# A change to a kernel

A Trainium2 kernel in raw Bass. Each change is traced through the code before it is run; then its result is given, and at the end why.

## The inputs

From the reference program:

~~~python
kernel_name = 'mk_decoder_preln_d2_seqx_r8_8f3ab1'
~~~

The reference program's inputs, by name, type and shape:

~~~text
x: float32 [32, 128, 128]
ctx_1024: float32 [32, 77, 128]
L0_attn_W_attn: float32 [128, 384]
L0_attn_b_attn: float32 [384]
L0_attn_W_proj: float32 [128, 128]
L0_attn_b_proj: float32 [128]
L0_xattn_ln1_w: float32 [128]
L0_xattn_ln1_b: float32 [128]
L0_xattn_ln2_w: float32 [128]
L0_xattn_ln2_b: float32 [128]
L0_xattn_Wq: float32 [128, 1024]
L0_xattn_Wkv: float32 [128, 2048]
L0_xattn_Wo: float32 [1024, 128]
L0_ffn_w_gate: float32 [384, 128]
L0_ffn_w_up: float32 [384, 128]
L0_ffn_w_down: float32 [128, 384]
L1_attn_w_qkv: float32 [384, 128]
L1_attn_w_out: float32 [128, 128]
L1_attn_b_out: float32 [128]
L1_xattn_Wq: float32 [128, 128]
L1_xattn_bq: float32 [128]
L1_xattn_Wkv: float32 [128, 256]
L1_xattn_bkv: float32 [256]
L1_xattn_Wproj: float32 [128, 128]
L1_xattn_bproj: float32 [128]
L1_ffn_gate_w: float32 [64, 128]
L1_ffn_gate_bias: float32 [64]
L1_ffn_eg_w: float32 [64, 64, 128]
L1_ffn_eu_w: float32 [64, 64, 128]
L1_ffn_ed_w: float32 [64, 128, 64]
L1_ffn_sg_w: float32 [128, 128]
L1_ffn_su_w: float32 [128, 128]
L1_ffn_sd_w: float32 [128, 128]
~~~

## The kernel

This version passes the check below. Parts that the changes do not touch are left out, as marked.

~~~python
from contextlib import ExitStack
import concourse.bass as bass
import numpy as np
from concourse import mybir
F32 = mybir.dt.float32
BF16 = mybir.dt.bfloat16
F32R = mybir.dt.float32r
I16 = mybir.dt.int16
I32 = mybir.dt.int32
U16 = mybir.dt.uint16
ALU = mybir.AluOpType
ACT = mybir.ActivationFunctionType
AX = mybir.AxisListType
B, T, C, L = 32, 128, 128, 77
H, D = 16, 8
HC, NC = 4, 4
XH, XD = 16, 64
XC = XH // 2
EPS = 1e-5
MASKED = -1e30
class Names:
    pass
def wait(engine, semaphore, value):
    if isinstance(semaphore, Count):
        semaphore, value = semaphore.semaphore, value + semaphore.before
    if not isinstance(value, int) or value > 0:
        engine.wait_ge(semaphore, value)
def exists(b):
    return not isinstance(b, int) or 0 <= b < B
def tok(t, b):
    if isinstance(b, int):
        return t[:, b * 128:(b + 1) * 128]
    return t[:, bass.ds(b * 128, 128)]
def one(t, b, p=128):
    if isinstance(b, int):
        return t[0:p, b:b + 1]
    return t[0:p, bass.ds(b, 1)]
class Attention:
    def __init__(self, keys, cross, paired, first_value, split_weights, measures_context, causal, mask, wq, wk, wv, wo, bq, bk, bv, base):
        self.keys, self.cross, self.first_value, self.split_weights = keys, cross, first_value, split_weights
        self.paired, self.ahead = paired, 8 if paired else 6
        self.measures_context, self.causal, self.mask = measures_context, causal, mask
        self.columns = keys + keys % 2
        self.wq, self.wk, self.wv, self.wo = wq, wk, wv, wo
        self.bq, self.bk, self.bv, self.base = bq, bk, bv, base
# ... lines 46 to 51 stand in the diff
        return self.q_pack[:, b % SLOTS, c, :]
    def keys_of_heads(self, b, c):
        if self.paired:
            return self.k_diag[:, b // 2 % RING, :, c, self.columns * (b % 2):self.columns * (b % 2 + 1)]
# ... lines 56 to 61 stand in the diff
        return self.q_pack[DATA:128, b % SLOTS, :, :]
    def wait_loaded(self, engine, b):
        if self.paired:
            wait(engine, self.s.loaded[b // 2 % SLOTS], 80 * (b // 2 // SLOTS) + 80)
        else:
            wait(engine, self.s.loaded[b % SLOTS], 80 * (b // SLOTS) + 80)
class Count:
    def __init__(self, semaphore, before):
        self.semaphore, self.before = semaphore, before
class AttentionSemaphores:
    NAMES = ("normed", "based", "transposed", "inputs_t", "keyed", "queries", "keys", "query_lows", "key_lows",
             "packed", "valued", "values", "widened", "scores", "maxed", "max_t", "max_s",
             "scores_t", "exped", "selected", "weighted", "sums_s", "sums_t", "recips", "heads_out", "heads_t", "heads_s",
             "projected_out", "updated", "measured", "loaded0", "loaded1", "loaded2", "loaded3")
    def __init__(self, sem, stage):
        def count(name, total):
            return Count(sem[name], stage * total)
        self.normed = count("normed", B)
        self.based = count("based", B)
        self.transposed = count("transposed", B)
        self.inputs_t = count("inputs_t", B)
        self.keyed = count("keyed", B)
        self.queries = count("queries", B)
        self.keys = count("keys", B)
        self.query_lows = count("query_lows", B)
        self.key_lows = count("key_lows", B)
        self.packed = count("packed", 48 * B)
        self.loaded = [Count(sem[f"loaded{k}"], (0, 20 * B, 30 * B)[stage]) for k in range(SLOTS)]
        self.valued = count("valued", B)
        self.values = count("values", B)
        self.widened = count("widened", B)
        self.scores = count("scores", NC * B)
        self.maxed = count("maxed", NC * B)
        self.max_t = count("max_t", B)
        self.max_s = count("max_s", B)
        self.scores_t = count("scores_t", NC * B)
        self.exped = count("exped", NC * B)
        self.selected = Count(sem["selected"], (0, NC * B, 2 * NC * B)[stage])
        self.weighted = count("weighted", NC * B)
        self.sums_s = count("sums_s", B)
        self.sums_t = count("sums_t", B)
        self.recips = count("recips", B)
        self.heads_out = count("heads_out", B)
        self.heads_t = count("heads_t", B)
        self.heads_s = count("heads_s", B)
        self.projected_out = count("projected_out", B)
        self.updated = count("updated", B)
# ... lines 109 to 114 stand in the diff
ROWS = 32
FED = PARTS * PART
DATA = HC * FED
SUM = D
def place(a, b):
    if not isinstance(b, int) or 0 <= b < B:
        return a, b
    if b >= B and a.later is not None:
        return a.later, b - B
    if b < 0 and a.earlier is not None:
        return a.earlier, b + B
    return None
def over_sequences(body):
    for b in range(B):
        body(b, b % SLOTS)
def two(t, q):
    if isinstance(q, int):
        return t[:, q * 128:q * 128 + 256]
    return t[:, bass.ds(q * 128, 256)]
def save_rows(engine, m, a, places, v):
    for src, rows, part in places:
        view = src[:] if src in (m.q_lo, m.k_lo) else src[:].bitcast(F32)
        engine.dma_start(rows[v, :, PART * part:PART * part + PART].rearrange("j r c t -> (r c) j t"),
                         view[:, 0:rows.shape[-1]]).then_inc(a.s.packed.semaphore, 16)
def load_rows(engine, a, b):
    s, u, v = a.s, b % SLOTS, b // 2 % 2
    wait(engine, s.packed, 96 * (b // 2) + 96)
    wait(engine, s.scores_t, NC * (b - SLOTS) + NC)
    at = 128 * (b % 2)
    engine.dma_start(a.q_pack[0:DATA, u, :, :].bitcast(F32),
                     a.q_rows[v].rearrange("j r c t -> (j r) c t")[:, :, at:at + 128]).then_inc(s.loaded[u].semaphore, 16)
    for j in range(HC):
        engine.dma_start(a.k_diag[FED * j:FED * j + FED, u, j, :, :].bitcast(F32),
                         a.k_rows[v, j, :, :, at:at + a.columns]).then_inc(s.loaded[u].semaphore, 16)
def attention_tensor(pe, nc, m, a, tail=None, in_gap=None):
    def transpose_inputs(a, q, v, maxima_before):
        s = a.s
        wait(pe, s.normed, q + 2)
        wait(pe, s.values, q)
        wait(pe, s.max_s, maxima_before)
        for k in range(2):
            last = nc.tensor.transpose(m.front[:, 128 * k:128 * k + 128], m.xn[:, k, :], m.ident[:])
        if a.cross:
            wait(pe, s.keys, q)
# ... lines 159 to 162 left out
    def ask(a, q):
        wait(pe, a.s.inputs_t, q + 2)
        wait(pe, a.s.keys, q)
        nc.tensor.matmul(m.asked[:, 0:256], a.wq, m.xt[:], start=True, stop=True)
    def key(a, q):
        n = 2 * a.columns
        nc.tensor.matmul(m.asked[:, 256:256 + n], a.wk, m.ct[:, 0:n] if a.cross else m.xt[:], start=True, stop=True)\
            .then_inc(a.s.keyed.semaphore, 2)
    def value(a, q, maxima_before):
        wait(pe, a.s.values, q)
        wait(pe, a.s.max_s, maxima_before)
        kv_t = m.ct if a.cross else m.xt
        if a.first_value:
            for k in range(2):
                nc.tensor.matmul(m.front[:, 128 + k:129 + k], a.wv, m.xt[:, 128 * k:128 * k + 1],
                                 start=True, stop=True)
        for k in range(2):
            last = nc.tensor.matmul(m.front[0:a.keys, 256 + 128 * k:384 + 128 * k],
                                    kv_t[:, a.columns * k:a.columns * k + a.keys], a.wv, start=True, stop=True)
        last.then_inc(a.s.valued.semaphore, 2)
    def scores(a, b, u, c):
        s, j = a.s, NC * b + c
        if c == 0:
            a.wait_loaded(pe, b)
        wait(pe, s.maxed, j - 1)
        bank = m.score[c % 2][:, 0:HC * a.columns]
        if a.mask is not None:
            nc.tensor.matmul(bank, m.ident_b[:], a.mask(c), start=True, stop=False)
        nc.tensor.matmul(bank.rearrange("p (h k) -> p h k", h=HC), a.queries(b, c)[0:DATA], a.keys_of_heads(b, c)[0:DATA],
                         start=a.mask is None, stop=True)\
            .then_inc(s.scores.semaphore, 1)
    def transpose_maxima(a, b, values_before):
        wait(pe, a.s.maxed, NC * b + NC)
        wait(pe, a.s.values, values_before)
        nc.tensor.matmul(m.front[DATA:128, 0:128], m.nmx[:, b % 2].rearrange("p h k c -> p (h k c)").bitcast(F32), m.ident[:],
                         start=True, stop=True)\
            .then_inc(a.s.max_t.semaphore, 1)
    def scores_t(a, b, u, c):
        s, j = a.s, NC * b + c
        if c == 0:
            wait(pe, s.max_s, b + 1)
        wait(pe, s.exped, j - 1)
        bank = m.flip[c % 2]
        for h in range(HC):
            last = nc.tensor.matmul(bank[0:a.keys, 128 * h:128 * h + 128], a.keys_of_head(b, c, h),
                                    a.queries(b, c), start=True, stop=True)
        last.then_inc(s.scores_t.semaphore, 1)
    def weigh(a, b, u, c):
        s, j = a.s, NC * b + c
        wait(pe, s.selected if a.causal else s.exped, j + 1)
        if c == 0:
            wait(pe, s.sums_s, b)
# ... lines 215 to 221 stand in the diff
        wait(pe, a.s.sums_s, b + 1)
        wait(pe, a.s.updated, b)
        for c in range(NC):
            last = nc.tensor.transpose(m.back[:, 128 * c:128 * c + 128], m.ys[:, 128 * c:128 * c + 128], m.ident[:])
        last.then_inc(a.s.sums_t.semaphore, 1)
    def transpose_heads(a, b):
        wait(pe, a.s.heads_out, b + 1)
        nc.tensor.transpose(m.back[:, 0:128], m.o[:], m.ident[:]).then_inc(a.s.heads_t.semaphore, 1)
    def project_out(a, b):
        wait(pe, a.s.heads_s, b + 1)
        nc.tensor.matmul(m.back[:, 128:256], m.ot[:], a.wo, start=True, stop=True).then_inc(a.s.projected_out.semaphore, 1)
    def body(b, u):
# ... lines 234 to 245 stand in the diff
                scores_t(*place(a, b + 1), (u + 1) % SLOTS, 0)
            if c < NC - 1 and place(a, b + 2):
                scores(*place(a, b + 2), (u + 2) % SLOTS, c + 1)
            elif c == NC - 1 and place(a, b + 3):
                scores(*place(a, b + 3), (u + 3) % SLOTS, 0)
            if c == 0 and u % 2 == 0 and front:
                transpose_inputs(*front, (u + a.ahead) // 2 % 2, maxima_before)
            if c == 0 and u % 2 == 1 and front:
                value(*front, maxima_before)
            if c == 1 and before:
                transpose_sums(*before)
            if c == 2 and before:
                transpose_heads(*before)
            if c == 2 and u % 2 == 0 and front:
                ask(*front)
            if c == 3 and u % 2 == 0 and front:
                key(*front)
            if c == 3 and before:
                project_out(*before)
            if c == 3 and place(a, b + 2):
                owner, n = place(a, b + 2)
                done = b - u % 2 + a.ahead + 2 * (u % 2)
                transpose_maxima(owner, n, min(done, B) if isinstance(b, int) and a.later is None else done if owner is a else done - B)
            if tail is not None and isinstance(b, int):
                tail(b, c)
    def front(q, v, maxima_before):
        transpose_inputs(a, q, v, maxima_before)
        ask(a, q)
        key(a, q)
        value(a, q, maxima_before)
    def opening(n):
        if n in (3, 5):
            transpose_inputs(a, n - 3, (n - 3) // 2, 0)
        if n in (4, 6):
            ask(a, n - 4)
            key(a, n - 4)
            value(a, n - 4, 0)
    def run():
        front(4, 0, 0)
        for b in range(2):
            for c in range(NC):
                scores(a, b, b, c)
            wait(pe, a.s.max_s, b)
            transpose_maxima(a, b, 6)
        front(6, 1, 2)
        scores(a, 2, 2, 0)
        scores_t(a, 0, 0, 0)
        over_sequences(body)
    if a.earlier is None and a.paired:
        return opening, run
    def keep_busy(n):
        for _ in range(n):
            nc.tensor.matmul(m.mixed[:, 0:128], m.ident[:], m.ident[:], start=True, stop=True)
    if a.earlier is None:
        pe.wait_ge(m.s.weights, m.weights_in)
        keep_busy(16)
        front(0, 0, 0)
        front(2, 1, 0)
        front(4, 0, 0)
        pe.wait_ge(m.s.masks, m.masks_in)
        for b in range(2):
            for c in range(NC):
                scores(a, b, b, c)
            wait(pe, a.s.max_s, b)
            transpose_maxima(a, b, 6)
        scores(a, 2, 2, 0)
        pe.wait_ge(m.s.zeros, 4)
        pe.wait_ge(m.s.sloped, 16 * SLOTS + 16)
# ... lines 314 to 321 stand in the diff
        if in_gap is not None:
            in_gap(1)
        transpose_heads(a, B - 1)
        if in_gap is not None:
            in_gap(2)
        project_out(a, B - 1)
def attention_scalar(act, nc, m, a, fill_last=None, rest_roots=None, tail=None, in_gap=None):
    def copy_inputs(a, q):
        wait(act, a.s.transposed, q + 2)
        wait(act, a.s.valued, q)
        if a.cross:
            nc.scalar.copy(m.ct[:, 0:2 * a.columns].rearrange("p (k t) -> p k t", k=2),
                           m.asked[:, 0:256].rearrange("p (k t) -> p k t", k=2)[:, :, 0:a.columns])
        nc.scalar.copy(m.xt[:], m.front[:, 0:256]).then_inc(a.s.inputs_t.semaphore, 2)
    def query(a, q, high):
        if high:
            nc.scalar.activation(m.q_hi[:], m.asked[:, 0:256], ACT.Identity, bias=a.bq, scale=float(D) ** -0.5)\
                .then_inc(a.s.queries.semaphore, 2)
        else:
            wait(act, a.s.keyed, q + 2)
            wait(act, a.s.packed, 48 * q)
            nc.scalar.activation(m.q_lo[:], m.asked[:, 0:256], ACT.Identity, bias=a.bq, scale=float(D) ** -0.5)
    def key(a, q, high):
        n = 2 * a.columns
        if high:
            nc.scalar.activation(m.k_hi[:, 0:n], m.asked[:, 256:256 + n], ACT.Identity, bias=a.bk, scale=1.0)\
                .then_inc(a.s.keys.semaphore, 2)
        else:
            nc.scalar.activation(m.k_lo[:, 0:n], m.asked[:, 256:256 + n], ACT.Identity, bias=a.bk, scale=1.0)
    def save_key_highs(a, q):
        wait(act, a.s.keys, q + 2)
        save_rows(act, m, a, ((m.k_hi, a.k_rows, 0), (m.k_hi, a.k_rows, 1)), q // 2 % 2)
    def copy_maxima(a, b):
        wait(act, a.s.max_t, b + 1)
        nc.scalar.copy(a.maxima(b), m.front[DATA:128, 0:128].unsqueeze(1).broadcast_to([128 - DATA, NC, T]))\
            .then_inc(a.s.max_s.semaphore, 1)
# ... lines 358 to 365 stand in the diff
        wait(act, a.s.sums_t, b)
        nc.scalar.copy(m.ys[:], m.mixed[:]).then_inc(a.s.sums_s.semaphore, 1)
    def copy_heads(a, b):
        wait(act, a.s.heads_t, b + 1)
        wait(act, a.s.projected_out, b)
        extra = one(m.v0, b) if a.first_value else a.bv
        nc.scalar.activation(m.ot[:], m.back[:, 0:128], ACT.Identity, bias=extra, scale=1.0).then_inc(a.s.heads_s.semaphore, 1)
    def body(b, u):
        before, front = place(a, b - 1), place(a, b - u % 2 + a.ahead)
        for c in range(NC):
            exponentials(a, b, c)
            if c == 0 and place(a, b + 1) and not (b == 0 and a.earlier is None):
                copy_maxima(*place(a, b + 1))
            if c == 0 and before:
                copy_sums(*before)
            if c == 1 and u % 2 == 0 and front:
                copy_inputs(*front)
            if c == 0 and u % 2 == 1 and front:
                query(*front, high=False)
            if c == 1 and u % 2 == 1 and front:
                query(*front, high=True)
                key(*front, high=False)
            if c == 2 and u % 2 == 1 and front:
                key(*front, high=True)
                if not a.paired:
                    save_key_highs(*front)
            if c == 3 and before:
                copy_heads(*before)
            if tail is not None and isinstance(b, int):
                tail(b, c)
    def front(q):
        for high in (False, True):
            query(a, q, high)
        for high in (False, True):
            key(a, q, high)
    def opening():
        root_scalar(act, nc, m, m.s, 7, at=EARLY)
        copy_inputs(a, 0)
        front(0)
        copy_inputs(a, 2)
        front(2)
        copy_inputs(a, 4)
# ... lines 408 to 439 left out
def attention_vector(dve, nc, m, a, link, rest_statistics=None, rest_variances=None, rest_norms=None, tail=None, in_gap=None):
# ... lines 441 to 446 left out
    def values(a, q):
# ... lines 448 to 451 left out
        nc.vector.tensor_copy(two(a.v_store, q)[0:a.keys], m.front[0:a.keys, 256:512]).then_inc(a.s.values.semaphore, 2)
    def maxima(a, b, c):
# ... lines 454 to 457 left out
        nc.vector.tensor_reduce(m.nmx[:, b % 2, :, 0, c],
                                m.score[c % 2][:, 0:HC * a.columns].rearrange("p (h k) -> p h k", h=HC)[:, :, 0:a.keys],
# ... lines 460 to 479 left out
    def context_statistics(b):
        dve.wait_ge(m.s.ctx_in, 16 * SLOTS)
# ... lines 482 to 484 left out
    def body(b, u):
        for c in range(NC):
# ... lines 487 to 489 left out
            if c == 1 and a.measures_context and exists(b - SLOTS):
                context_statistics(b - SLOTS)
            if c == 3 and a.measures_context and isinstance(b, int) and b >= B - SLOTS:
# ... lines 493 to 543 left out
        values(a, 0)
        normalise(a, 4)
        values(a, 2)
        rest_statistics()
        values(a, 4)
        normalise(a, 6)
        for c in range(NC):
            maxima(a, 0, c)
        rest_variances()
        for c in range(NC):
            maxima(a, 1, c)
        rest_norms()
        maxima(a, 2, 0)
    over_sequences(body)
    if a.later is None:
        update(a, B - 2)
        statistics(a, B - 2)
        if in_gap is not None:
            in_gap()
        heads_out(a, B - 1)
        update(a, B - 1)
        statistics(a, B - 1)
        wait(dve, a.s.measured, B)
def attention_pool(pool, nc, m, a, fill_later=None, tail=None):
    def add_base(a, q):
        wait(pool, a.s.normed, q + 2)
        pair = two(m.x, q).rearrange("p (k c) -> p k c", k=2)
        nc.gpsimd.tensor_tensor(pair, pair, a.base.unsqueeze(1).broadcast_to([128, 2, C]), ALU.add)\
            .then_inc(a.s.based.semaphore, 2)
    def query_lows(a, q):
        wait(pool, a.s.queries, q + 2)
        nc.gpsimd.tensor_tensor(m.q_lo[:], m.q_lo[:], m.q_hi[:].bitcast(F32), ALU.subtract)\
            .then_inc(a.s.query_lows.semaphore, 2)
    def key_lows(a, q):
        wait(pool, a.s.keys, q + 2)
        n = 2 * a.columns
        nc.gpsimd.tensor_tensor(m.k_lo[:, 0:n], m.k_lo[:, 0:n], m.k_hi[:, 0:n].bitcast(F32), ALU.subtract)\
            .then_inc(a.s.key_lows.semaphore, 2)
    def widen_values(a, b, u):
        wait(pool, a.s.values, b + 1)
        wait(pool, a.s.weighted, NC * (b - 1))
        nc.gpsimd.tensor_copy(m.vx[0:a.keys, u % 2, :, 0:D],
# ... lines 586 to 592 stand in the diff
        if a.causal:
            select(b, 0)
        if place(a, b + 1):
            widen_values(*place(a, b + 1), u + 1)
        if a.causal:
            select(b, 1)
        if tail is not None:
            tail(b)
        if u % 2 == 1 and place(a, b - 1 + a.ahead):
            query_lows(*place(a, b - 1 + a.ahead))
        if a.causal:
            select(b, 2)
        if u % 2 == 1 and place(a, b - 1 + a.ahead):
            key_lows(*place(a, b - 1 + a.ahead))
        if a.causal:
            select(b, 3)
        if u % 2 == 1 and place(a, b + 1 + a.ahead):
            add_base(*place(a, b + 1 + a.ahead))
        if a.split_weights:
            split_experts(pool, nc, m, m.es, b, u % 2)
        if fill_later is not None:
            fill_later(b)
    if a.earlier is None:
        for q in range(0, a.ahead, 2):
            add_base(a, q)
            query_lows(a, q)
            key_lows(a, q)
        widen_values(a, 0, 0)
        add_base(a, a.ahead)
    over_sequences(body)
def attention_sync(sp, m, a, load_context=None, load_experts=None, load_more=None, load_slopes=None):
    def save_queries(a, q):
        v = q // 2 % 2
        wait(sp, a.s.query_lows, q + 2)
        if a.paired and q >= SLOTS:
            a.wait_loaded(sp, q - SLOTS)
        elif q == SLOTS:
            a.wait_loaded(sp, 0)
            a.wait_loaded(sp, 1)
        save_rows(sp, m, a, ((m.q_hi, a.q_rows, 0), (m.q_lo, a.q_rows, 1), (m.q_hi, a.q_rows, 2)), v)
    def save_keys(a, q):
        wait(sp, a.s.key_lows, q + 2)
# ... lines 635 to 642 left out
    def load_pair(a, p):
# ... lines 644 to 646 left out
        sp.dma_start(a.q_pack[0:DATA, p % RING, :, :, :].rearrange("r c k t -> r (c k t)").bitcast(F32),
                     a.q_rows[p % 2].rearrange("j r c t -> (j r) (c t)")).then_inc(s.loaded[p % SLOTS].semaphore, 16)
        for j in range(HC):
            sp.dma_start(a.k_diag[FED * j:FED * j + FED, p % RING, j, :, :].bitcast(F32), a.k_rows[p % 2, j])\
                .then_inc(s.loaded[p % SLOTS].semaphore, 16)
# ... lines 652 to 662 left out
    def by_sequences(b):
        if place(a, b + SLOTS):
            load_rows(sp, *place(a, b + SLOTS))
        if b % 2 == 1 and place(a, b - 1 + a.ahead):
            save_rest(*place(a, b - 1 + a.ahead))
    def by_pairs(b):
        if b % 2 == 1 and place(a, b + a.ahead + 1) and place(a, b + a.ahead + 1)[0].cross:
# ... lines 670 to 676 left out
    def save_highs_first(q):
# ... lines 678 to 680 left out
        wait(sp, a.s.keys, q + 2)
# ... lines 682 to 686 left out
    if a.earlier is None and a.paired:
# ... lines 688 to 690 left out
        save_queries(a, SLOTS)
        save_keys(a, SLOTS)
        load_pair(a, 2)
    elif a.earlier is None:
# ... lines 695 to 700 left out
        save_queries(a, SLOTS)
        save_keys(a, SLOTS)
# ... lines 703 to 710 left out
class WideSemaphores:
    def __init__(self, sem, stage):
# ... lines 713 to 725 left out
        self.probs = sem(f"{stage}_probs")
        self.probs_t = sem(f"{stage}_probs_t")
        self.probs_s = sem(f"{stage}_probs_s")
        self.weighted = sem(f"{stage}_weighted")
# ... lines 730 to 751 left out
def wide_tensor(pe, nc, m, s, first):
# ... lines 753 to 788 left out
    def transpose_probs(p, v, n):
        j, k = STEPS * p + n, n % 2
        pe.wait_ge(s.probs, j + 1)
        wait(pe, s.prob_lows, j - 1)
        for part in range(2):
            for h in range(2):
                at = 256 * part + 128 * h
                last = nc.tensor.transpose(m.flip[k][:, at:at + 128],
                                           m.pw[:, k, h, 128 * part:128 * part + 128], m.ident[:])
        last.then_inc(s.probs_t, 1)
    def weigh(p, v, n):
        j, c, k = STEPS * p + n, n // 2, n % 2
        if n == 0:
            pe.wait_ge(s.contexts, 2 * p + 2)
        if k == 0:
            wait(pe, s.head_lows, XC * p + c - 1)
        pe.wait_ge(s.prob_lows, j + 1)
        for part in range(2):
            keys = slice(256 * part, 256 * part + 256)
            last = in_parts(m.mix[c % 2][:, 256 * k:256 * k + 256], m.kv_hi[:, v, k, part, :], m.kv_lo[:, v, k, part, :],
                            m.pwt_hi[:, k, keys], m.pwt_lo[:, k, keys], part == 0, part == 1)
        last.then_inc(s.weighted, 1)
# ... lines 811 to 826 left out
    def body(p, v):
        for n in range(STEPS):
# ... lines 829 to 832 left out
            if pair_exists(after(p, v, n - 1)[0]):
                weigh(*after(p, v, n - 1))
# ... lines 835 to 852 left out
    def tail(b, c):
        if (b, c) == (27, 1):
            pe.wait_ge(m.s.products_in, m.product_loads)
            wait(pe, first.keys, B)
# ... lines 857 to 873 left out
    def run():
# ... lines 875 to 877 left out
        weigh(PAIRS - 1, 1, STEPS - 1)
# ... lines 879 to 881 left out
def wide_scalar(act, nc, m, s):
# ... lines 883 to 887 left out
    def exponentials(p, v, n):
        j, k = STEPS * p + n, n % 2
        act.wait_ge(s.maxed, j + 1)
        wait(act, s.probs, j - 1)
# ... lines 892 to 896 left out
    def copy_probs(p, v, n):
        j, k = STEPS * p + n, n % 2
        act.wait_ge(s.probs_t, j + 1)
        wait(act, s.weighted, j - 1)
        nc.scalar.copy(m.pwt_hi[:, k, :], m.flip[k][:]).then_inc(s.probs_s, 1)
    def copy_heads(p, v, c):
        act.wait_ge(s.weighted, STEPS * p + 2 * c + 2)
# ... lines 904 to 948 left out
def wide_vector(dve, nc, m, s, first, link):
# ... lines 950 to 972 left out
    def reciprocals(p, v, n):
        j, k = STEPS * p + n, n % 2
        dve.wait_ge(s.exped, j + 1)
        wait(dve, s.probs, j - 1)
        nc.vector.reciprocal(m.rw[:, k, :], m.sums[:, k, 0:2]).then_inc(s.summed, 1)
    def prob_lows(p, v, n):
        j, k = STEPS * p + n, n % 2
        dve.wait_ge(s.probs_s, j + 1)
        nc.vector.tensor_tensor(m.pwt_lo[:, k, :], m.flip[k][:], m.pwt_hi[:, k, :].bitcast(F32),
# ... lines 982 to 1092 left out
def wide_pool(pool, nc, m, s, first):
    def probabilities(p, v, n):
# ... lines 1095 to 1097 left out
        nc.gpsimd.tensor_tensor(m.pw[:, k, :, 0:KW], m.ew[:, k, :, :],
                                m.rw[:, k, :].unsqueeze(2).broadcast_to([128, 2, KW]), ALU.mult)\
            .then_inc(s.probs, 1)
# ... lines 1101 to 1103 left out
    def inputs(p, v, step):
# ... lines 1105 to 1108 left out
        elif step == 1:
            pool.wait_ge(s.scaled, 2 * p + 2)
            wait(pool, s.weighted, STEPS * (p - 1))
# ... lines 1112 to 1144 left out
    def run():
# ... lines 1146 to 1148 left out
        wait(pool, first.weighted, NC * B)
# ... lines 1150 to 1447 left out
def moe_tensor(pe, nc, m, s):
# ... lines 1449 to 1496 left out
    def body(g, u):
        before, after = group_exists(g - 1), group_exists(g + 1)
        for k in range(NT):
# ... lines 1500 to 1504 left out
            elif before:
                project_down(g - 1, k - LAG + NT)
            if k == 5 and before:
# ... lines 1508 to 1548 left out
def moe_scalar(act, nc, m, s):
# ... lines 1550 to 1574 left out
    def body(g, u):
        before, after = group_exists(g - 1), group_exists(g + 1)
        for k in range(NT):
            if k == LAG and before:
# ... lines 1579 to 1582 left out
            elif before:
# ... lines 1584 to 1610 left out
def moe_vector(dve, nc, m, s, cross, link):
# ... lines 1612 to 1706 left out
    def body(g, u):
        before, after = group_exists(g - 1), group_exists(g + 1)
        for k in range(NT):
# ... lines 1710 to 1712 left out
            elif before:
# ... lines 1714 to 1716 left out
            if k == 6 and before:
# ... lines 1718 to 1728 left out
    def tail(b, c):
        if 0 <= NC * (b - 23) + c < NORM_STEPS:
            wait(dve, cross.measured, 8)
            norm_alone(nc, m, link, m.stats, m.rstd, m.shift, 128, EARLY, NC * (b - 23) + c)
        if (b, c) == (26, 2):
            wait(dve, cross.packed, 48 * B)
# ... lines 1735 to 1773 left out
def moe_sync(sp, m, s, cross, out, x_view):
# ... lines 1775 to 1779 left out
    def load_share(g, u, k):
        if k == 0:
            sp.wait_ge(s.rows_saved, 32 * g + 32)
        if isinstance(g, int) and g == 0 and k < SHARES:
            wait(sp, cross.scores_t, NC * (B - 4 if k < 2 else B - 2))
# ... lines 1785 to 1922 left out
def program(nc, io, out):
    arena = ExitStack()
    with arena:
# ... lines 1926 to 1928 left out
            def sb(name, shape, dtype=F32):
                return stack.enter_context(nc.sbuf_tensor(name, shape, dtype))
# ... lines 1931 to 1934 left out
        sb = placer(arena)
# ... lines 1936 to 1957 left out
        m.causal = sb("causal", [128, HC * T], BF16)
        m.xn = sb("xn", [128, 2, C])
        m.cs = sb("cs", [128, 4, C])
        m.nmax = sb("nmax", [128, 2, HC])
# ... lines 1962 to 1990 left out
        with ExitStack() as part:
# ... lines 1992 to 1995 left out
            m.k_diag0 = over("k_diag0", [128, SLOTS, HC, NC, T], F32R)
            m.q_pack0 = over("q_pack0", [128, SLOTS, NC, T], F32R)
        with ExitStack() as part:
# ... lines 1999 to 2005 left out
            m.unused_attn0 = over("unused_attn0", [128, SLOTS * NC * (HC + 1) * T - 4 * 1024 - 2 * T])
# ... lines 2007 to 2012 left out
        with ExitStack() as part:
            over = placer(part)
            m.k_diag1 = over("k_diag1", [128, RING, HC, NC, 2 * T], F32R)
# ... lines 2016 to 2023 left out
        with ExitStack() as part:
            over = placer(part)
            m.unused = over("unused", [128, 2])
        with ExitStack() as part:
            over = placer(part)
            m.unused_front = over("unused_front", [128, NC * 2 * T])
            m.share_b = over("share_b", [128, SHARES, 512])
            m.ms = over("ms", [128, GB * E])
            m.w = over("w", [128, GB * E])
            m.share_t = over("share_t", [128, 256])
            m.gs = over("gs", [128, GB * EG])
            m.ga = over("ga", [128, GB * EG])
            m.ge = over("ge", [128, GB * EG])
            m.gp = over("gp", [128, GB * EG])
            m.gq = over("gq", [128, GB * EG])
            m.g8 = over("g8", [128, GB, 8])
            m.m8 = over("m8", [128, GB, 8])
            m.na = over("na", [128, GB])
            m.tw = over("tw", [128, GB])
            m.tx = over("tx", [128, GB])
            m.ty = over("ty", [128, GB])
        with ExitStack() as part:
            over = placer(part)
            m.q_pack2 = over("q_pack2", [128, RING, NC, 2, T], F32R)
        with ExitStack() as part:
            over = placer(part)
            m.g16 = over("g16", [128, 3, FT * QW], I16)
            m.u16 = over("u16", [128, 2, FT * QW], U16)
        m.score_hi = sb("score_hi", [128, XH, C], F32R)
        m.out_hi = sb("out_hi", [128, XH, C], F32R)
        with ExitStack() as part:
            over = placer(part)
            m.raw = over("raw", [128, 2, 3, 128])
        m.wug = sb("wug", [128, 2 * FT * C])
        m.wdn = sb("wdn", [128, FI])
        m.ys = sb("ys", [128, NC * T])
        m.o = sb("o", [128, C])
        m.ot = sb("ot", [128, T])
        with ExitStack() as part:
            over = placer(part)
            m.kv = over("kv", [128, 2, 2, 2, C])
            m.kvt_hi = over("kvt_hi", [128, 2, 2, T], F32R)
            m.pw = over("pw", [128, 2, 2, 256])
# ... lines 2067 to 2073 stand in the diff
            m.ew = over("ew", [128, 2, 2, KW])
        with ExitStack() as part:
            over = placer(part)
            m.rq = over("rq", [128, 2, 512])
            m.rqt = over("rqt", [128, 2, 512])
            m.up16 = over("up16", [128, FT * B * T], I16)
            m.sig = over("sig", [128, 2, FT * QW])
            m.wug_t = over("wug_t", [128, 2 * FT * C])
            m.wdn_t = over("wdn_t", [128, FI])
        with ExitStack() as part:
            over = placer(part)
            m.xg = over("xg", [128, GB, C])
            m.xf = over("xf", [128, 512])
            m.x_hi0 = over("x_hi0", [128, 512], F32R)
            m.x_hi1 = over("x_hi1", [128, 512], F32R)
            m.x_lo1 = over("x_lo1", [128, 512], F32R)
            m.sl = over("sl", [128, 2, 512])
# ... lines 2091 to 2096 stand in the diff
            m.sq = over("sq", [128, GB * E])
            m.yt = over("yt", [128, 512])
        m.x_hi, m.x_lo = (m.x_hi0, m.x_hi1), (m.x_lo0, m.x_lo1)
        m.q_hi = sb("q_hi", [128, 2 * T], F32R)
        m.q_lo = sb("q_lo", [128, 2 * T])
        m.k_hi = sb("k_hi", [128, 2 * T], F32R)
        m.k_lo = sb("k_lo", [128, 2 * T])
# ... lines 2104 to 2110 stand in the diff
            over = placer(part)
            m.v_store0 = over("v_store0", [128, B * C])
            m.unused_alibi = over("unused_alibi", [128, H * T], BF16)
            m.alibi = over("alibi", [128, H * T], BF16)
        with ExitStack() as part:
            over = placer(part)
            m.unused_values = over("unused_values", [128, B * C + H * T // 2])
            m.out_lo = over("out_lo", [128, XH, C], F32R)
            m.ca = over("ca", [128, 2, C])
        m.k_diag2 = sb("k_diag2", [128, RING, HC, NC, 2 * (L + L % 2)], F32R)
        m.bank = bank = [arena.enter_context(nc.psum_tensor(f"bank{i}", [128, 512], F32)) for i in range(8)]
        m.score, m.flip, m.front = bank[0:2], bank[2:4], bank[6]
        m.mix, m.ask, m.out, m.products = bank[4:6], bank[6], bank[7], bank[7]
        m.mixed, m.back, m.asked = bank[4], bank[5], bank[7]
        m.gate_bank, m.up_bank, m.h1, m.out_bank, m.misc = bank[0:2], bank[2:4], bank[4:6], bank[6], bank[7]
        m.s, m.es = Names(), Names()
        m.s.loaded = [sem(f"all_loaded{k}") for k in range(x_parts)]
        m.s.patterns = sem("all_patterns")
        m.s.weights = sem("all_weights")
        m.s.masks = sem("all_masks")
        m.s.scaled = sem("all_scaled")
        m.s.filled = sem("all_filled")
        m.s.sloped = sem("all_sloped")
        m.s.products_in = sem("all_products_in")
        m.s.affine_in = sem("all_affine_in")
        m.s.wide_in = sem("all_wide_in")
        m.s.ctx_in = sem("all_ctx_in")
        m.s.stats = sem("all_stats")
        m.s.quantised = sem("all_quantised")
        m.s.to_root = sem("all_to_root")
        m.s.rooted = sem("all_rooted")
        m.s.chain = sem("all_chain")
        m.s.zeros = sem("all_zeros")
        m.s.route = sem("all_route")
        m.s.stored = sem("all_stored")
        m.es.split_hi, m.es.split = sem("experts_split_hi"), sem("experts_split")
        m.es.raw = [sem("experts_raw0"), sem("experts_raw1")]
        shared = {n: sem(f"attention_{n}") for n in AttentionSemaphores.NAMES}
        s0, s3, s4 = (AttentionSemaphores(shared, n) for n in range(3))
        s1, s2, s5 = WideSemaphores(sem, "wide"), FeedForwardSemaphores(sem, "ffn"), ExpertSemaphores(sem, "moe")
        m.fs = s2
        s4.copied = [sem("cross_copied0"), sem("cross_copied1")]
        col = lambda k: m.cols[:, k:k + 1]
        attn0 = Attention(
            keys=T, cross=False, paired=False, first_value=False, split_weights=False, measures_context=True,
            causal=True, mask=lambda c: m.alibi[:, 512 * c:512 * c + 512],
            wq=m.w0[:, 0:128], wk=m.w0[:, 128:256], wv=m.w0[:, 256:384], wo=m.w0o[:],
            bq=col(0), bk=col(1), bv=col(2), base=m.bases[:, 0, :])
        attn1 = Attention(
            keys=T, cross=False, paired=True, first_value=True, split_weights=False, measures_context=False,
            causal=True, mask=lambda c: m.causal[:],
            wq=m.w3[:, 0:128], wk=m.w3[:, 128:256], wv=m.w3[:, 256:384], wo=m.w3o[:],
            bq=col(6), bk=col(6), bv=None, base=m.bases[:, 1, :])
        cross = Attention(
            keys=L, cross=True, paired=True, first_value=False, split_weights=True, measures_context=False, causal=False, mask=None,
            wq=m.w4q[:], wk=m.w4kv[:, 0:128], wv=m.w4kv[:, 128:256], wo=m.w4o[:],
# ... lines 2167 to 2172 stand in the diff
            a.q_rows, a.k_rows = (nc.dram_tensor(f"{side}_rows{n}", (2, HC, FED, NC, 2 * columns), F32, kind="Internal").ap()
                                  for side, columns in (("q", T), ("k", a.columns)))
        alibi_rows = nc.dram_tensor("alibi_slopes", (128 - DATA, H * T), F32, kind="Internal").ap()
        m.share_rows = nc.dram_tensor("share_rows", (2, E, 512), F32, kind="Internal").ap()
        def row(name, p=128):
            return io[name].rearrange("(a c) -> a c", a=1).broadcast_to([p, io[name].shape[0]])
        tiles = lambda a: a.rearrange("(n p) c -> p n c", p=128)
        first_loads = [
            (m.w0[:], io["attn0_wqkv"]), (m.w0o[:], io["L0_attn_W_proj"]), (m.ident[:], io["identity"]),
            (m.ident_b[:], io["identity_b"]), (m.cols[:, 0:6], io["bias_columns"]), (m.bases[:, 0, :], row("L0_attn_b_proj"))]
        m.weights_in = 16 * len(first_loads)
        mask_loads = [(m.alibi[:], io["alibi"])]
        m.masks_in = 16 * len(mask_loads)
        product_loads = [(m.wide_w[:, 4 * g:4 * g + 4, :, :], io["wide_w"][:, 4 * g:4 * g + 4]) for g in range(4)]
        m.product_loads = 16 * len(product_loads)
        affine_loads = [
            (m.affine[:, 0, :], row("L0_xattn_ln2_w")), (m.affine[:, 1, :], row("L0_xattn_ln2_b")),
            (m.affine[:, 2, :], row("L0_xattn_ln1_w")), (m.affine[:, 3, :], row("L0_xattn_ln1_b"))]
        later_loads = [
            (m.wug[:, 0:FI].rearrange("p (n c) -> p n c", c=C), tiles(io["L0_ffn_w_up"])),
            (m.wug[:, FI:2 * FI].rearrange("p (n c) -> p n c", c=C), tiles(io["L0_ffn_w_gate"])),
            (m.wdn[:], io["L0_ffn_w_down"]), (m.causal[:], io["causal"]), (m.w3[:], io["attn1_wqkv_t"]),
            (m.w3o[:], io["attn1_wout_t"]), (m.bases[:, 1, :], row("L1_attn_b_out")),
            (m.w4q[:], io["cross_wq"]), (m.w4kv[:], io["cross_wkv"]), (m.w4o[:], io["L1_xattn_Wproj"]),
            (m.bases[:, 2, :], row("L1_xattn_bproj")), (m.gate_w[:], io["moe_gate_t"]),
            (m.gate_b[:], row("L1_ffn_gate_bias")), (m.fresh_e[:], io["fresh_experts"]),
            (m.fresh_g[:], io["fresh_groups"])]
        m.wide_loads = 16 * len(later_loads)
        with nc.Block() as block:
            @block.sync
            def _(sp):
                x_view = m.x[:].rearrange("t (b c) -> t b c", c=C)
                ctx_view = m.ctx[0:L, :].rearrange("t (b c) -> t b c", c=C)
                def load_x(k):
                    sp.dma_start(x_view[:, k * per:(k + 1) * per, :],
                                 io["x"][k * per:(k + 1) * per].rearrange("b t c -> t b c"))\
                        .then_inc(m.s.loaded[k], 16)
                def load_more(b):
                    if b < SLOTS:
                        sp.dma_start(ctx_view[:, b * per:(b + 1) * per, :],
                                     io["ctx_1024"][b * per:(b + 1) * per].rearrange("b t c -> t b c"))\
                            .then_inc(m.s.ctx_in, 16)
# ... lines 2215 to 2237 left out
                def load_slopes():
                    sp.wait_ge(m.s.filled, 2)
                    for u in range(SLOTS):
# ... lines 2241 to 2250 left out
                attention_sync(sp, m, cross, load_context, load_experts)
# ... lines 2252 to 2255 left out
            def _(pool):
# ... lines 2257 to 2265 left out
                def clear_values(before):
                    nc.gpsimd.memset(m.vx[:], 0.0).then_inc(m.s.zeros, 1)
                    pool.wait_ge(m.s.zeros, before + 1)
                    nc.gpsimd.memset(m.vx[:, :, :, SUM:SUM + 1], 1.0).then_inc(m.s.zeros, 1)
# ... lines 2270 to 2286 left out
                attention_pool(pool, nc, m, cross, tail=tail)
# ... lines 2288 to 2290 left out
            def _(act):
# ... lines 2292 to 2316 left out
                attention_scalar(act, nc, m, cross, tail=tail, in_gap=gap)
                run_experts()
            @block.vector
            def _(dve):
# ... lines 2321 to 2354 left out
                attention_vector(dve, nc, m, cross, link, tail=tail)
                run_experts()
            @block.tensor
            def _(pe):
# ... lines 2359 to 2366 left out
                attention_tensor(pe, nc, m, cross, tail, gap)
                run_experts()
def constants():
# ... lines 2370 to 2375 left out
    causal = np.repeat(hidden[:, None, :], HC, 1)
    alibi = at[None, :] * slope[:, None]
    alibi = np.where(future[:, None, :], np.float32(MASKED), alibi[None])
    blocks = np.zeros((128, RING, HC, NC), np.float32)
    alibi_rows = np.zeros((HC, 2, NC, HC, NC, T), np.float32)
    for j in range(HC):
        for c in range(NC):
            blocks[DATA + j * 2 * NC + c, :, j, c] = 1.0
            alibi_rows[j, 0, c, j, c] = 1.0
            alibi_rows[j, 1, c, j, c] = at * slope[c * HC + j]
# ... lines 2386 to 2391 left out
def layouts(w):
    place = np.arange(C)
    order = 32 * (place // HC % NC) + D * (place % HC) + place // (NC * HC)
# ... lines 2395 to 2432 left out
~~~

## The check

Each version is built for the chip and then run in the instruction-level simulator with its race detector on. The run must end, and the outputs must be finite and agree with the reference within bounds. A version can fail by a data race, a semaphore race, a deadlock, NaN or inf, wrong values, a read of memory that it has not written, or a refusal by the build. The simulator fills memory that was never written with NaN and refuses most reads of bytes that still belong to an earlier tile.

## Change 1, to the kernel above

~~~diff
--- before.py
+++ after.py
@@ -46,6 +46,7 @@
         self.k_diag = self.q_pack = self.v_store = None
         self.q_rows = self.k_rows = self.ones = None
         self.s = self.earlier = self.later = None
+        self.quarters_before = 0
     def queries(self, b, c):
         if self.paired:
             return self.q_pack[:, b // 2 % RING, c, b % 2, :]
@@ -56,6 +57,8 @@
         return self.k_diag[:, b % SLOTS, :, c, :]
     def keys_of_head(self, b, c, h):
         return self.keys_of_heads(b, c)[:, h, 0:self.keys]
+    def quarter(self, b, c):
+        return (self.quarters_before + NC * b + c) % QUARTERS
     def maxima(self, b):
         if self.paired:
             return self.q_pack[DATA:128, b // 2 % RING, :, b % 2, :]
@@ -109,6 +112,7 @@
         self.measured = count("measured", B)
 SLOTS = 4
 RING = 3
+QUARTERS = 5
 FIRST, SECOND = slice(0, B // 2), slice(B // 2, B)
 EARLY, REST = slice(0, 8), slice(8, B)
 PARTS, PART = 3, 8
@@ -215,7 +219,7 @@
             wait(pe, s.widened, b + 1)
         for h in range(HC):
             last = nc.tensor.matmul(m.mixed[ROWS * h:ROWS * h + ROWS, 128 * c:128 * c + 128],
-                                    m.vx[0:a.keys, u % 2, HC * c + h, :], m.pt[0:a.keys, c, h, :],
+                                    m.vx[0:a.keys, u % 2, HC * c + h, :], m.pt[0:a.keys, a.quarter(b, c), h, :],
                                     start=True, stop=True)
         last.then_inc(s.weighted.semaphore, 1)
     def transpose_sums(a, b):
@@ -234,12 +238,9 @@
         before, front = place(a, b - 1), place(a, b - u % 2 + a.ahead)
         maxima_before = b + 2 - (B if front and front[0] is not a else 0)
         for c in range(NC):
-            if c == 2:
-                weigh(a, b, u, 0)
-                weigh(a, b, u, 1)
             if c == 0 and before:
-                weigh(*before, (u - 1) % SLOTS, 2)
-                weigh(*before, (u - 1) % SLOTS, 3)
+                for quarter in range(NC):
+                    weigh(*before, (u - 1) % SLOTS, quarter)
             if c < NC - 1:
                 scores_t(a, b, u, c + 1)
             elif place(a, b + 1):
@@ -314,8 +315,8 @@
         scores_t(a, 0, 0, 0)
     over_sequences(body)
     if a.later is None:
-        weigh(a, B - 1, SLOTS - 1, 2)
-        weigh(a, B - 1, SLOTS - 1, 3)
+        for quarter in range(NC):
+            weigh(a, B - 1, SLOTS - 1, quarter)
         if in_gap is not None:
             in_gap(0)
         transpose_sums(a, B - 1)
@@ -358,8 +359,8 @@
     def exponentials(a, b, c):
         s, j = a.s, NC * b + c
         wait(act, s.scores_t, j + 1)
-        wait(act, s.weighted, j - NC + 1)
-        nc.scalar.activation(m.pt[0:a.keys, c, :, :].rearrange("p h t -> p (h t)"), m.flip[c % 2][0:a.keys, :],
+        wait(act, s.weighted, j - QUARTERS + 1)
+        nc.scalar.activation(m.pt[0:a.keys, a.quarter(b, c), :, :].rearrange("p h t -> p (h t)"), m.flip[c % 2][0:a.keys, :],
                              ACT.Exp).then_inc(s.exped.semaphore, 1)
     def copy_sums(a, b):
         wait(act, a.s.weighted, NC * b + NC)
@@ -586,7 +587,7 @@
                               tok(a.v_store, b)[0:a.keys].rearrange("p (h d) -> p h d", d=D)).then_inc(a.s.widened.semaphore, 1)
     def select(b, c):
         wait(pool, a.s.exped, NC * b + c + 1)
-        probs = m.pt[:, c, :, :]
+        probs = m.pt[:, a.quarter(b, c), :, :]
         nc.gpsimd.affine_select(probs, probs, [[0, HC], [1, T]], ALU.is_ge, 0.0, base=0, channel_multiplier=-1)\
             .then_inc(a.s.selected.semaphore, 1)
     def body(b, u):
@@ -2067,7 +2068,7 @@
             m.pwt_hi = over("pwt_hi", [128, 2, 512], F32R)
             m.pwt_lo = over("pwt_lo", [128, 2, 512], F32R)
             m.rw = over("rw", [128, 2, 2])
-            m.unused_pads = over("unused_pads", [128, 72])
+            m.unused_pads = over("unused_pads", [128, 72 + (QUARTERS - NC) * HC * T])
             m.kvt = over("kvt", [128, 2, 2, 256])
             m.kvt_lo = over("kvt_lo", [128, 2, 2, T], F32R)
             m.qs = over("qs", [128, 2, 2, 2, T])
@@ -2091,6 +2092,7 @@
             m.h = over("h", [128, 2, 512])
             m.h_hi = over("h_hi", [128, 3, 512], F32R)
             m.h_lo = over("h_lo", [128, 3, 512], F32R)
+            m.unused_quarters = over("unused_quarters", [128, (QUARTERS - NC) * HC * T])
             m.sa = over("sa", [128, GB * E])
             m.se = over("se", [128, GB * E])
             m.sp = over("sp", [128, GB * E])
@@ -2104,7 +2106,7 @@
         m.xt = sb("xt", [128, 2 * T])
         m.ct = sb("ct", [128, 2 * T])
         m.vx = sb("vx", [128, 2, H, ROWS])
-        m.pt = sb("pt", [128, NC, HC, T])
+        m.pt = sb("pt", [128, QUARTERS, HC, T])
         m.nmx = sb("nmx", [128, 2, HC, 2, NC], F32R)
         m.rs = sb("rs", [128, H])
         with ExitStack() as part:
@@ -2167,6 +2169,7 @@
             bq=col(3), bk=col(4), bv=col(5), base=m.bases[:, 2, :])
         attn0.s, attn1.s, cross.s = s0, s3, s4
         attn1.later, cross.earlier = cross, attn1
+        cross.quarters_before = NC * B
         stages = (attn0, m.k_diag0, m.q_pack0, m.v_store0), (attn1, m.k_diag1, m.q_pack1, m.v_store1), \
                  (cross, m.k_diag2, m.q_pack2, m.v_store2)
         for n, (a, a.k_diag, a.q_pack, a.v_store) in enumerate(stages):
~~~

### Trace

1. The hunks in order.
- `Attention.__init__` gains `quarters_before = 0`.
- `quarter(b, c)` gives `(quarters_before + 4b + c) % 5`.
- `QUARTERS = 5` is added.
- `weigh` reads `m.pt[..., a.quarter(b, c), ...]`.
- In the tensor `body`, `weigh(b,0)` and `weigh(b,1)` leave c == 2, and all four quarters of `before` run at c == 0.
- The final block weighs all four quarters of B-1.
- `exponentials` waits `weighted` for `j - QUARTERS + 1` and writes the ring slot.
- `select` uses the ring slot.
- `unused_pads` grows by 512 words, `unused_quarters` (512 words) is new in the expert overlay, and `pt` grows from 2048 to 2560 words.
- `cross.quarters_before = NC * B`.

2. Slot reuse inside one stage. Exponential j writes slot (`quarters_before` + j) % 5, last used by j-5. `weigh` of j-5 is increment number j-4 of `weighted`, and the wait is for j-5+1 = j-4. For attn0, j = 0..4 give values -4..0 and no wait; j = 5 waits 1 (weigh of j = 0), j = 63 waits 59 (weigh of j = 58) and j = 127 waits 123 (weigh of j = 122). `weigh` itself waits `selected` or `exped` for j+1, so `select` of the old contents is also ordered. The reuse distance is exact.

3. Slot reuse across attn1 and cross. Cross j = 0 has slot 128 % 5 = 3; attn1 j = 123 also has slot 3. The cross wait is 256 + 0 - 4 = 252, and attn1's weigh of j = 123 makes the count 128 + 124 = 252. The two agree. In cross body 0, `before` is (attn1, 31), so `a.quarter` takes attn1's offset: slots 124..127 % 5 = 4, 0, 1, 2, as written by attn1's own exponentials. Without the offset, cross would restart at slot 0 while the count assumed a continuous ring; the assignment closes that.

4. attn0 to attn1. attn1 restarts at slot 0, whose last attn0 user is j = 125, yet the wait at j = 0 is only 128 - 4 = 124. Does this leave a race? attn0 has no `later`; its end weighs all of B-1, and ScalarE's `copy_sums(B-1)` waits `NC*b + NC` = 128 on `weighted`. attn1's exponentials come later on the same engine. All earlier readers are complete by then.

5. Does the later `weigh` starve ScalarE? In tensor body b, c == 0 issues weigh(b-1,0..3). Exponential (b,c) waits 4b+c-4.
- For c = 0 it needs 4b-4, which is weigh(b-2,3), issued in body b-1.
- For c = 1, 2 and 3 it needs weigh(b-1,0), (b-1,1) and (b-1,2), issued at the top of body b.
- Between body b's c == 0 and the next, TensorE issues `scores_t(b,3)`, which needs `exped` 4b+2, and `scores_t(b+1,0)`, which needs 4b+3, that is exponential (b,2), waiting `weighted` 4b-2. At b = 10 that is 38, and body 10 has already reached 40.

With a ring of four and this order, exponential (b,1) would still wait only for weigh(b-1,1), also in body b; five leave it looser.

6. First and last trips. Body 0 of attn0 has no `before`; exponentials 0..3 need no `weighted`, and exponential 4 = (1,0) waits 0. TensorE body 1 then weighs 0..3, needing `selected` up to 4, which GpSimd provides in body 0. At the end, body 31 weighs b = 30, and the closing block weighs b = 31 with `SLOTS - 1` = 3, so vx half 1, matching 31 % 2. Exponential 127 waits 123, inside the 124 reached in body 31.

7. GpSimd's chain. `widen_values(b+1)` waits `weighted` 4b, weigh(b-1,3), issued in tensor body b. That weigh needs `select(b-1,3)`, which sits in GpSimd body b-1, earlier in its program. `query_lows` and `key_lows` ahead of `select(b-1,3)` need `queries` and `keys` from ScalarE body b-1, c = 1 and 2, which rest on `scores_t(b-1,2)` issued in tensor body b-1, c = 1. No cycle appears. The vx half being overwritten belonged to b-1, all weighed.

8. Sums bank. `weigh(b,0)` waits `sums_s` for b, meaning `copy_sums(b-1)` has read `m.mixed`. That copy runs in ScalarE body b, c == 0, and needs `weighted` 4b (tensor body b) and `sums_t` b-1 (transpose_sums(b-2), tensor body b-1, c == 1). `transpose_sums(b-1)` in body b, c == 1 needs `sums_s` b. Bank 4 is therefore not written while ScalarE reads it, which the Trainium skill's PSUM page demands between two engines.

9. Overlay offsets after `m.ot`, in fp32 words. q_hi to k_lo take 0..1024, xt and ct end at 1536, vx at 2560, pt now at 5120 (was 4608), nmx at 5184 and rs at 5200 (was 4688). In the wide overlay, kv, kvt_hi, pw, pwt_hi and pwt_lo end at 4608. rw starts there; with a 32-byte allotment it ends at 4616, and pads of 72 + 512 end at 5200, where kvt again starts with v_store0. The old sum, 4616 + 72 = 4688, confirms the layout.

10. New overlap: rw now lies on pt slot 4 instead of nmx. Entering wide: VectorE writes rw after its attn0 `update(B-1)`, which follows the projection of heads built from `sums_t` and hence from all weighs. Leaving wide: GpSimd reads rw and increments `s.probs`; `transpose_probs` waits `s.probs`, and ScalarE's `copy_probs` waits `probs_t` before any attn1 exponential on that engine. Both directions are ordered.

11. Expert overlay. Everything up to h_lo keeps its address, while k_diag2 moves by 512; `unused_quarters` moves sa and what follows by the same 512, so their place inside k_diag2 is unchanged. The h, h_hi and h_lo buffers lie over pt, nmx, rs and k_diag2, and some may now touch slot 4. Their writers are left out, as are those of the gap code; the end of cross passes ScalarE through `copy_sums(B-1)`, after all weighs. Whether another engine writes earlier is not shown.

12. attn1's opening uses, among others, front, xt and the q and k buffers, all below offset 2560 and unmoved. Whether v_store1 moved is not printed.

13. Operands and space. The slot is a Python integer, since `over_sequences` is a Python range; slices stay `[0:keys, slot, :, :]`, with the same dtype and partition start 0. `quarter` differs from the loop variable of that name in `body`, which is local and passed as c. Each slot is written on partitions 0:keys before weigh reads 0:keys. Growth is 2 KiB per partition; the total cannot be formed from the printed lines.

14. Weighing. The riskiest new access is exponential j over the slot of j-5, closed by `wait(act, s.weighted, j - QUARTERS + 1)` and, at the stage boundary, by `cross.quarters_before = NC * B`. rw over slot 4 closes through `probs_t`. What remains open is unseen: total space and early expert writers. The forecast is a pass.

Verdict before the run: it passes the check (chance of passing: 82 in 100).

### Result

The version passed the check. It also gave the right result on a Trainium2 chip.

## Why change 1 passed

A near version read memory that it had not written, or went out of bounds:

~~~text
RuntimeError: Attempt to read data for sbuf tensor k_diag2 (id: 155) accessed memory that's potentially conflicting with
  - sa (line 1931, 
~~~

From that version to this one:

~~~diff
--- before.py
+++ after.py
@@ -2093,4 +2093,5 @@
             m.h_hi = over("h_hi", [128, 3, 512], F32R)
             m.h_lo = over("h_lo", [128, 3, 512], F32R)
+            m.unused_quarters = over("unused_quarters", [128, (QUARTERS - NC) * HC * T])
             m.sa = over("sa", [128, GB * E])
             m.se = over("se", [128, GB * E])
~~~

The place where the near version broke is the expert overlay. `m.pt = sb("pt", [128, QUARTERS, HC, T])` grows by 512 words per partition, and `m.k_diag2`, placed behind it, moves up by 512. The expert buffers form another overlay over that space, and `sa` follows `h_lo` there. Without `m.unused_quarters`, `sa` keeps its old address and so lies 512 words lower relative to `k_diag2`. The near version lacked only that line, and its message names this pair: a read of `k_diag2` met bytes that conflict with `sa`.

`(QUARTERS - NC) * HC * T` is 512, so the pad moves `sa` and everything behind it as far as `k_diag2` moved, and their relative place is the passing kernel's again. Likely the lower place reached keys that the last cross pairs still read. `GB` and the writers of `sa` are not printed, so the exact words cannot be formed. The rule, that most reads of bytes now held by another tensor are refused, comes from the check and the message.

The ring itself is kept by `wait(act, s.weighted, j - QUARTERS + 1)`, and across attn1 and cross by `cross.quarters_before = NC * B`: cross j = 0 uses slot 3 and waits 252, the weigh of attn1's j = 123. A ring without these was not run.

The trace in hindsight. The forecast was right. Step 11 met the deciding place: `unused_quarters` moves `sa` and what follows by the same 512 as `k_diag2`. The last step nevertheless ranked the exponential's slot reuse as riskiest.

Step 12 is false in a detail: "front, xt and the q and k buffers, all below offset 2560". `m.front` is PSUM `bank[6]` and has no such offset; the others do end at or below 1536.

Step 11's "lie over pt, nmx, rs and k_diag2" rests on `GB`, which is not printed. Step 4 rests on a left-out call of `copy_sums(B-1)`. The run settles for this check the open doubts over total space, early expert writers and `v_store1`. The chip run was reported separately and gave the right result.

To carry over. When a buffer in a stack of overlays grows, work out which later buffers shift and check that each overlay sharing their bytes shifts equally, or that the new overlaps are ordered.
